# A change to a kernel

A Trainium2 kernel in raw Bass. Each change is traced through the code before it is run; then its result is given, and at the end why.

## The inputs

From the reference program:

~~~python
kernel_name = 'mk_conv_preact_d4_conv_nchw1024_r2_3c9fa2'
~~~

The reference program's inputs, by name, type and shape:

~~~text
x: float32 [8, 512, 32, 32]
L0_conv_conv_w: float32 [512, 537]
L0_conv_conv_b: float32 [512]
L1_conv_in_proj_w: float32 [1536, 512]
L1_conv_in_proj_b: float32 [1536]
L1_conv_dw_w: float32 [512, 1, 3]
L1_conv_dw_b: float32 [512]
L1_conv_dbc_w: float32 [34, 512]
L1_conv_dbc_b: float32 [34]
L1_conv_A_log: float32 [2, 8]
L1_conv_Dparam: float32 [2]
L1_conv_mobius: float32 [2, 4]
L1_conv_out_proj_w: float32 [512, 512]
L1_conv_out_proj_b: float32 [512]
L2_conv_weight: float32 [512, 512]
L2_conv_bias: float32 [512, 1]
L3_conv_weight: float32 [512, 512]
L3_conv_bias: float32 [512, 1]
~~~

## The kernel

This version passes the check below. Parts that the changes do not touch are left out, as marked.

~~~python
from contextlib import ExitStack
import numpy as np
import concourse.bass as bass
from concourse import mybir
F32, F16, I32 = mybir.dt.float32, mybir.dt.float16, mybir.dt.int32
ALU, ACT, AX = mybir.AluOpType, mybir.ActivationFunctionType, mybir.AxisListType
P = 128
B, C, H, W = 8, 512, 32, 32
N = H * W
KC = C // P
HALF = 512
NT = N // P
S, HEADS = 8, 2
# ... lines 14 to 20 left out
WIN = 2 * P
PITCH = WIN + 4
# ... lines 23 to 71 left out
def build(nc, d):
    at, packed = constants()
    with ExitStack() as ctx:
# ... lines 75 to 78 left out
        w_hi = {"L0": sb("w0_hi", [P, KC, C], F16), "in": sb("win_hi", [P, KC, 3 * C], F16),
                "L2": sb("w2_hi", [P, KC, C], F16), "L3": sb("w3_hi", [P, KC, C], F16)}
        w_lo = {"L0": sb("w0_lo", [P, KC, C], F16), "in": sb("win_lo", [P, KC, 3 * C], F16),
                "L2": sb("w2_lo", [P, KC, C], F16), "L3": sb("w3_lo", [P, KC, C], F16)}
# ... lines 83 to 89 left out
        ident, upto, after, same8, after8 = map(const, ("ident", "upto", "after", "same8", "after8"))
        X = (sb("x_even", [P, KC, N]), sb("x_odd", [P, KC, N]))
        buf_a = sb("buf_a", [P, KC * N])
        buf_b = sb("buf_b", [P, KC * N + 16])
        gate = sb("gate", [P, KC, N])
# ... lines 95 to 109 left out
        par = sb("par", [P, 64])
# ... lines 111 to 120 left out
        a_hi, a_lo = pair(buf_a)
# ... lines 122 to 124 left out
        conv_in = buf_b[:, 0:KC * (N + 2)].rearrange("p (b n) -> p b n", b=KC)
        conv_out = res[:, 2:4, :]
# ... lines 127 to 130 left out
        gram = rows[:, 0:NT * PITCH].rearrange("p (t w) -> p t w", t=NT)
# ... lines 132 to 149 left out
        ps = [ctx.enter_context(nc.psum_tensor(f"bank{i}", [P, HALF], F32)) for i in range(8)]
# ... lines 151 to 154 left out
        gram_ps = lambda t: ps[gram_bank[t // 2]][:, (t % 2) * WIN:(t % 2 + 1) * WIN]
# ... lines 156 to 167 left out
        d_score = [nc.dram_tensor(f"d_score{h}", (P, NT), F32, kind="Internal").ap() for h in range(HEADS)]
        d_y = [nc.dram_tensor(f"d_y{h}", (N, DH), F32, kind="Internal").ap() for h in range(HEADS)]
        B0, BIN, BCONV, BOUT, BL2, BL3, TAP, WMAX, SCL, INV = 0, 4, 16, 20, 24, 28, 32, 44, 48, 52
        WI = {"L0": 0, "in": 1, "L2": 2, "L3": 3}
# ... lines 172 to 182 left out
        per = dict(x_in=16 * KC, early_in=16 * KC, x_out=16 * KC,
                   gram_mm=NT, gram_d=NT, norm_t=1, norm_max=2, norm_pow=2, norm_row=1, norm_out=16, norm_in=16, norm_m=2, gram_ev=NT,
# ... lines 185 to 192 left out
                   y_out0=64, y_out1=64, y_in00=8 * NT, y_in01=8 * NT, y_in10=8 * NT, y_in11=8 * NT, yt_mm=2 * KC, y_gate=2 * KC, y_res=2 * KC, silu2=8)
        for g in range(4):
# ... lines 195 to 201 stand in the diff
                eng.wait_ge(s[name], m * per[name] + n)
        def images(eng, image):
# ... lines 204 to 217 left out
        def in_unit_at(q):
            part, u = divmod(q, 8)
            return (part,) + half_of(u)
        def is_first(m):
            return isinstance(m, int) and m == 0
        block = ctx.enter_context(nc.Block())
        wsrc = {"L0": (d["w0t"], C), "in": (d["wint"], 3 * C), "L2": (d["w2t"], C), "L3": (d["w3t"], C)}
        flat = lambda t: t[:, :, :].rearrange("p k n -> p (k n)")
        spare = flat(X[1])
        stage = {"L0": spare[:, 0:KC * C], "L2": spare[:, 0:KC * C], "L3": spare[:, KC * C:2 * KC * C]}
        in_stage = [flat(gate)[:, 0:3 * C], flat(gate)[:, 3 * C:6 * C], buf_b[:, 0:3 * C], buf_b[:, 3 * C:6 * C]]
        wchunks = {}
        for name in ("L0", "L2", "L3"):
            wchunks[name] = [(k, stage[name][:, k * C:(k + 1) * C]) for k in range(KC)]
# ... lines 232 to 238 stand in the diff
        rank_sum = sb("rank_sum", [P, HEADS * NT])
        wmax = sb("wmax", [P, 17])
        @block.sync
        def _(eng):
            def weights(name):
                src, n = wsrc[name]
                for k, v in wchunks[name]:
                    eng.dma_start(v, src[k * P:(k + 1) * P, :]).then_inc(s["w_in_" + name], 16)
            for k in range(KC):
                eng.dma_start(X[0][:, k, :], d["x"][0, k * P:(k + 1) * P, :]).then_inc(s["x_in"], 16)
# ... lines 249 to 252 left out
            weights("in")
            eng.wait_ge(s["pad_zero"], 1)
# ... lines 255 to 269 stand in the diff
                def band_in(pair):
                    wait(eng, f"gram_out{pair}", m, 16)
# ... lines 272 to 274 left out
                def norms_around():
                    wait(eng, "norm_row", m, 1)
                    eng.dma_start(d_norm[0, REACH:REACH + N].rearrange("(t p) -> t p", t=NT), norm_row).then_inc(s["norm_out"], 16)
# ... lines 278 to 280 left out
                for pair in range(NT // 2):
                    wait(eng, "gram_ev", m, 2 * pair + 2)
                    eng.dma_start(d_gram[2 * pair:2 * pair + 2].rearrange("t p w -> p t w"),
                                  gram[:, 2 * pair:2 * pair + 2, :]).then_inc(s[f"gram_out{pair}"], 16)
# ... lines 285 to 291 left out
                    norms_around()
            def image(m, z, last=False):
# ... lines 294 to 300 stand in the diff
                    wait(eng, "gn_raw0", m + 1, 4)
                    early(2)
# ... lines 303 to 311 left out
                if not last:
                    wait(eng, "y_mm", m, 4 * HEADS)
                    for k in range(KC):
                        eng.dma_start(X[1 - z][:, k, :], d["x"][bass.ds(m + 1, 1), k * P:(k + 1) * P, :].rearrange("a p n -> (a p) n")).then_inc(s["x_in"], 16)
                    correlation(m + 1)
                for k in range(KC):
# ... lines 318 to 323 stand in the diff
        def _(eng):
            eng.memset(corr_stage, 0.0).then_inc(s["w_corrz"], 1)
# ... lines 326 to 328 left out
            def rstd(m, g):
                wait(eng, f"gn_var{g}", m, 3)
                eng.tensor_tensor(st[g][:, :, 4], st[g][:, :, 3], minus_half.broadcast_to([P, KC]), ALU.pow).then_inc(s[f"gn_rstd{g}"], 1)
# ... lines 332 to 345 left out
            def l0_add(m, z, u):
                o, c = half_of(u)
                wait(eng, "l0_evac", m, u + 1)
                eng.tensor_tensor(X[z][:, o, c], X[z][:, o, c], tmp[:, u % 3, :], ALU.add).then_inc(s["l0_add_pool"], 1)
# ... lines 350 to 352 left out
            def image(m, z, last=False):
                first = is_first(m)
                if first:
                    eng.wait_ge(s["w_lo_in"], KC)
# ... lines 357 to 359 left out
                eng.memset(conv_in[:, :, 0:N + 2:N + 1], 0.0).then_inc(s["conv_pad"], 1)
                l0_added(eng, m, 7)
                eng.nop(nofuse=True)
                eng.memset(hst, 0.0).then_inc(s["h_zero"], 1)
                wait(eng, "row_ready", m, 1)
# ... lines 365 to 371 stand in the diff
                        eng.nop(nofuse=True)
                    for t in range(NT):
# ... lines 374 to 389 left out
                diagonal(0)
# ... lines 391 to 396 stand in the diff
                    pads(m + 1)
                    rstd(m, 2)
                    norms(m + 1)
                    rstd(m, 3)
# ... lines 401 to 409 left out
            def in_low(n):
                k, v = wchunks["in"][n]
# ... lines 412 to 424 stand in the diff
        def _(eng):
            act = eng.activation
            eng.dma_start(cst[:, :], d["cst"]).then_inc(s["cst_in"], 16)
            eng.dma_start(mob[:, 0:8], d["mob"].broadcast_to([P, 8])).then_inc(s["mob_in"], 16)
            for name, col, n in (("b0", B0, 4), ("bin", BIN, 12), ("bconv", BCONV, 4), ("bout", BOUT, 4),
                                 ("bl2", BL2, 4), ("bl3", BL3, 4)):
                eng.dma_start(par[:, col:col + n], d[name]).then_inc(s["par_in"], 16)
            eng.dma_start(par[:, TAP:TAP + 3 * KC], d["taps"]).then_inc(s["par_in"], 16)
            eng.dma_start(bdbc_sb[:, :], d["bdbc"].broadcast_to([P, HEADS * J])).then_inc(s["par_in"], 16)
            eng.dma_start(mob[:, 24:40], d["alog"].broadcast_to([P, 16])).then_inc(s["a_in"], 16)
            eng.dma_start(par[:, 56:58], d["dpar"].broadcast_to([P, 2])).then_inc(s["a_in"], 16)
# ... lines 436 to 439 left out
            scale = lambda name: par[:, SCL + WI[name]:SCL + WI[name] + 1]
            def l0_weights():
# ... lines 442 to 447 stand in the diff
                return par[:, INV + WI[name]:INV + WI[name] + 1]
            def normalize(m, g, k, x, by_chunk=False):
                if k == 0 or by_chunk:
                    wait(eng, f"gn_bias{g}", m, k + 1 if by_chunk else 1)
                if k == 0 and g == 0:
                    wait(eng, "x_in", m, per["x_in"])
                if k == 0 and g == 2:
                    wait(eng, "y_out0", m, 64)
                    wait(eng, "y_out1", m, 64)
                act((a_hi if g == 3 and by_chunk else gn_hi_of[g])[:, k, :], x[:, k, :], ACT.Identity, bias=st[g][:, k, 5:6], scale=st[g][:, k, 4:5]).then_inc(s[f"gn_hi{g}"], 1)
                if k >= 2:
                    wait(eng, f"gn_split{g}", m, k - 1)
                act(normed[:, k % 2, :], x[:, k, :], ACT.Identity, bias=st[g][:, k, 5:6], scale=st[g][:, k, 4:5]).then_inc(s[f"gn_norm{g}"], 1)
            def in_weights(n):
                eng.wait_ge(s["w_scl"], 8)
                k, v = wchunks["in"][n]
                act(v, v, ACT.Copy, scale=scale("in")).then_inc(s["w_sc_in"], 1)
                eng.wait_ge(s["w_sc_in"], n + 1)
                act(w_hi["in"][:, k, :], v, ACT.Copy).then_inc(s["w_hi_in"], 1)
# ... lines 467 to 474 left out
            def l0_evac(m, u):
                o, _ = half_of(u)
                wait(eng, "l0_done", m, u + 1)
                if u >= 3:
                    l0_added(eng, m, u - 3)
                act(tmp[:, u % 3, :], ps[l0_bank[u]][:, :], ACT.Relu, bias=par[:, B0 + o:B0 + o + 1], scale=inv("L0")).then_inc(s["l0_evac"], 1)
            def out_evac(m, u):
                o, _ = out_unit_of(u)
                wait(eng, "out_done", m, u + 1)
                if u >= 3:
                    wait(eng, "out_add", m, u - 2)
                act(tmp[:, u % 3, :], ps[out_bank[u]][:, :], ACT.Silu, bias=par[:, BOUT + o:BOUT + o + 1]).then_inc(s["out_evac"], 1)
            def in_evac(m, q):
                part, o, c = in_unit_at(q)
                wait(eng, "in_done", m, q + 1)
                if part == 0:
                    dst = conv_in[:, o, 1 + c.start:1 + c.stop]
                else:
                    dst = (gate, res)[part - 1][:, o, c]
# ... lines 494 to 507 left out
            def image(m, z, last=False):
                first = is_first(m)
                pfac, qfac, pT, qT = scratch(z)
                wait(eng, "conv_pad", m, 1)
                fill = iter(range(24))
# ... lines 513 to 528 stand in the diff
                wait(eng, "sp_dve", m, 1)
                act(sm[:, 4, :], sm[:, 3, :], ACT.Exp, scale=-1.0).then_inc(s["sp_act"], 1)
# ... lines 531 to 548 left out
                def scan_factors(h):
                    for half in range(2):
                        wait(eng, "fac_tp", m, 4 * h + half + 1)
                        act(pT[:, half * HALF:(half + 1) * HALF], ps[factor_bank[h][0] + half][:, :], ACT.Copy,
                            scale=const("keep")[:, h:h + 1]).then_inc(s["fac_ptq"], 1)
# ... lines 554 to 574 left out
                filler(3)
# ... lines 576 to 582 stand in the diff
                    for u in range(3):
                        out_evac(m, u)
                    normalize(m + 1, 0, 3, X[1 - z])
# ... lines 586 to 612 left out
            for k in range(KC):
                normalize(0, 0, k, X[0])
            l0_weights()
            eng.wait_ge(s["a_in"], 64)
# ... lines 617 to 634 stand in the diff
        @block.vector
        def _(eng):
            TT, TS, STT = eng.tensor_tensor, eng.tensor_scalar, eng.scalar_tensor_tensor
# ... lines 638 to 656 left out
            def score_step(n):
                eng.wait_ge(s["p_score"], 5 + 2 * n)
                for h in range(HEADS):
# ... lines 660 to 690 left out
                    ins.then_inc(s["p_score"], 1)
            def maxima(name, views, col):
                eng.wait_ge(s["w_in_" + name], 16 * KC if name != "L0" else 16 * (KC + 3))
# ... lines 694 to 704 stand in the diff
                eng.tensor_copy(par[:, SCL + first:SCL + first + n], ps[7][:, 0:n]).then_inc(s["w_scl"], 1)
                eng.wait_ge(s["w_scl"], 4 * rnd + 1)
                TS(scl, scl, 0x7F800000, None, ALU.bitwise_and).then_inc(s["w_scl"], 1)
                eng.wait_ge(s["w_scl"], 4 * rnd + 2)
                TS(invs, scl, float(14 << 23), float(-(13 << 23)), ALU.max, ALU.add).then_inc(s["w_scl"], 1)
                eng.wait_ge(s["w_scl"], 4 * rnd + 3)
                TS(scl, invs, -1.0, float(254 << 23), ALU.mult, ALU.add).then_inc(s["w_scl"], 1)
                eng.wait_ge(s["w_scl"], 4 * rnd + 4)
            def low(name, k, v):
                return STT(w_lo[name][:, k, :], v, par[:, SCL + WI[name]:SCL + WI[name] + 1], w_hi[name][:, k, :],
                           ALU.mult, ALU.subtract)
            def stats(m, g, k, half, x):
                eng.bn_stats(bn[g][:, k, half, :], x[:, k, half * HALF:(half + 1) * HALF]).then_inc(s[f"gn_raw{g}"], 1)
            def aggregate(m, g, k, raw=None):
                wait(eng, f"gn_raw{g}", m, 3 * k + 2 if raw is None else raw)
                eng.nop(nofuse=True)
                eng.bn_aggr(st[g][:, k, 0:2], bn[g][:, k, :, :]).then_inc(s[f"gn_raw{g}"], 1)
# ... lines 722 to 753 left out
            def variance(m, g):
                mean, second, sq, var = (st[g][:, :, j] for j in range(4))
                wait(eng, f"gn_sum{g}", m, 1)
                eng.tensor_copy(st[g][:, :, 0:2], gn_ps[g]).then_inc(s[f"gn_var{g}"], 1)
                wait(eng, f"gn_var{g}", m, 1)
                TT(sq, mean, mean, ALU.mult).then_inc(s[f"gn_var{g}"], 1)
                wait(eng, f"gn_var{g}", m, 2)
                STT(var, second, EPS, sq, ALU.add, ALU.subtract).then_inc(s[f"gn_var{g}"], 1)
                if g >= 2:
                    TT(mean, mean, shift[:, g - 2, :], ALU.add).then_inc(s[f"gn_var{g}"], 1)
            def bias(m, g):
                if g >= 2:
                    wait(eng, f"gn_var{g}", m, 4)
                wait(eng, f"gn_rstd{g}", m, 1)
                STT(st[g][:, :, 5], st[g][:, :, 0], -1.0, st[g][:, :, 4], ALU.mult, ALU.mult).then_inc(s[f"gn_bias{g}"], 1)
            def split(m, g, k, last=False):
                wait(eng, f"gn_hi{g}", m, k + 1)
                wait(eng, f"gn_norm{g}", m, k + 1)
                hi, lo = (a_hi, a_lo) if g == 3 and last else (gn_hi_of[g], gn_lo_of[g])
                TT(lo[:, k, :], normed[:, k % 2, :], hi[:, k, :], ALU.subtract).then_inc(s[f"gn_split{g}"], 1)
            def input_stats(m, z):
                wait(eng, "x_in", m, per["x_in"])
                for k in range(KC):
                    stats(m, 0, k, 0, X[z])
                    stats(m, 0, k, 1, X[z])
                    if k:
                        aggregate(m, 0, k - 1)
                aggregate(m, 0, KC - 1)
                moments(m, 0)
# ... lines 783 to 789 stand in the diff
                if part:
                    for k in range(KC):
                        aggregate(m, 0, k, 8 + k)
            input_stats(0, 0)
            score_factors()
            variance(0, 0)
            maxima("L0", L0_VIEWS[0:2], 0)
            bias(0, 0)
# ... lines 798 to 812 stand in the diff
            def in_scales():
                eng.wait_ge(s["w_max"], 9)
                eng.tensor_reduce(par[:, 44:45], wmax[:, 5:9], AX.X, ALU.max).then_inc(s["w_maxc"], 1)
                scales(1, 1, 1)
            def rest_scales():
                eng.wait_ge(s["w_max"], 17)
                eng.tensor_reduce(par[:, 44:46], wmax[:, 9:17].rearrange("p (w k) -> p w k", k=KC), AX.X, ALU.max).then_inc(s["w_maxc"], 1)
                scales(2, 2, 2)
            def rest_lows():
                for name in ("L2", "L3"):
                    for n, (k, v) in enumerate(wchunks[name]):
                        eng.wait_ge(s["w_hi_" + name], n + 1)
                        low(name, k, v).then_inc(s["w_lo_rest"], 1)
            def small_factors():
                eng.wait_ge(s["par_in"], 16 * 8)
                eng.wait_ge(s["a_exp"], 2)
                TT(shift[:, 0, :], par[:, BL2:BL2 + KC], par[:, BL3:BL3 + KC], ALU.add)
                eng.tensor_copy(shift[:, 1, :], par[:, BL3:BL3 + KC])
                TS(amat[:, :, :], amat[:, :, :], -1.0, None, ALU.mult)
# ... lines 832 to 866 stand in the diff
                    eng.tensor_reduce(own, counts[:, :, NT * h:NT * h + NT].rearrange("p a q -> p q a"), AX.X, ALU.add).then_inc(s["p_count"], 1)
                    assert c + 1 == CMP_STEPS * (h + 1)
                    eng.wait_ge(s["p_count"], c + 1)
                    eng.tensor_copy(rank[:, h, :], own).then_inc(s["p_rank"], 1)
            rank_order = iter([(h, t) for h in range(HEADS) for t in range(NT)])
            def ranks(n):
                for _ in range(n):
                    rank_step(*next(rank_order))
            def gram_evac(m, t):
                a, z = (64 if t == 0 else 0), (WIN - 64 if t == NT - 1 else WIN)
                wait(eng, "gram_mm", m, (t | 1) + 1)
                eng.tensor_copy(gram[:, t, 2 + a:2 + z], gram_ps(t)[:, a:z]).then_inc(s["gram_ev"], 1)
            def diagonal_of(m, t):
                wait(eng, "gram_ev", m, t + 1)
                if t >= 2:
                    wait(eng, "gram_d", m, t - 1)
                eng.tensor_tensor_reduce(diag_room[:, t % 2, :], gram[:, t, 2 + 64:2 + 64 + P], ident, 1.0, 0.0,
                                         ALU.mult, ALU.add, square[:, 0, t:t + 1]).then_inc(s["gram_d"], 1)
# ... lines 885 to 891 left out
            def corr_factors(m):
# ... lines 893 to 907 left out
            def l0_unit(m, z, u):
                o, c = half_of(u)
                if u % 2:
                    wait(eng, "l0_evac", m, u + 1)
                    TT(X[z][:, o, c], X[z][:, o, c], tmp[:, u % 3, :], ALU.add).then_inc(s["l0_add_dve"], 1)
                    stats(m, 1, o, 0, X[z])
                    wait(eng, "l0_add_dve", m, o + 1)
                    eng.nop(nofuse=True)
                    stats(m, 1, o, 1, X[z])
                else:
                    wait(eng, "l0_add_pool", m, o + 1)
# ... lines 919 to 926 left out
            def add_unit(m, z, u, stage):
                o, c = half_of(u)
                wait(eng, f"l{stage}_done", m, u + 1)
                STT(X[z][:, o, c], ps[(l2_bank if stage == 2 else l3_bank)[u]][:, :], par[:, INV + stage:INV + stage + 1],
                    X[z][:, o, c], ALU.mult, ALU.add).then_inc(s[f"l{stage}_add"], 1)
            def l2_stats(m, z, u):
                wait(eng, "l2_add", m, u + 1)
                eng.nop(nofuse=True)
                stats(m, 3, u // 2, u % 2, X[z])
            def image(m, z, last=False):
                first = is_first(m)
                for k in range(KC):
# ... lines 939 to 959 stand in the diff
                for h in range(HEADS):
                    ins = TT(rows4[:, h, :, DH:ROW], ps[0][:, 0:NT * HEADS * J].rearrange("p (t h j) -> p h t j", t=NT, h=HEADS)[:, h],
                             bdbc_sb[:, h * J:(h + 1) * J].unsqueeze(1).broadcast_to([P, NT, J]), ALU.add)
# ... lines 963 to 966 left out
                STT(v(3), pre, -1.0, pre, ALU.mult, ALU.max).then_inc(s["sp_dve"], 1)
# ... lines 968 to 983 left out
                STT(pre, pre, 0.0, v(6), ALU.max, ALU.add).then_inc(s["sp_dve"], 1)
                wait(eng, "sp_dve", m, 10)
                for h in range(HEADS):
                    ins = TT(rows4[:, h, :, DH + 1:DH + 1 + S], rows4[:, h, :, DH + 1:DH + 1 + S],
# ... lines 988 to 1005 stand in the diff
                scan_states(m, 1)
                def gated(n, k, half):
                    wait(eng, "yt_mm", m, n + 1)
                    wait(eng, "silu2", m, 8)
                    wait(eng, "in_evac", m, 16 + 2 * k + 2)
                    c = slice(half * HALF, (half + 1) * HALF)
                    TT(gate[:, k, c], ps[yt_bank[k][half]][:, :], gate[:, k, c], ALU.mult).then_inc(s["y_gate"], 1)
                    wait(eng, "y_gate", m, n + 1)
                    TT(gate[:, k, c], gate[:, k, c], res[:, k, c], ALU.add).then_inc(s["y_res"], 1)
                gated(0, 0, 0)
# ... lines 1016 to 1037 stand in the diff
                    if u > KC + 1:
                        aggregate(m, 2, u - KC - 2, u)
# ... lines 1040 to 1129 left out
            def scan_masks(m, h):
                dt, _, cst_c = scan_columns(h)
# ... lines 1132 to 1142 left out
            def scan_factors(m, h, z):
                _, wgt, cst_c = scan_columns(h)
                pfac, qfac, _, _ = scratch(z)
# ... lines 1146 to 1149 left out
                def exponents(n):
                    dst, lo, cols = ((pfac, 0, P), (qfac, P, P), (arg8[:, :, :].rearrange("p a s -> p (a s)"), 2 * P, 64))[n]
# ... lines 1152 to 1177 left out
            def scan_states(m, h):
# ... lines 1179 to 1184 left out
                for c in range(NT - 1):
# ... lines 1186 to 1191 left out
                    else:
                        wait(eng, "h_st", m, 7 * h + c)
                        STT(hst[hp, c, :], hst[hp, c - 1, :], gam[:, h, c:c + 1], inc, ALU.mult, ALU.add).then_inc(s["h_st"], 1)
                wait(eng, "fac_diag", m, h + 1)
                for half in range(2):
                    wait(eng, "mm_m", m, 2 * h + half + 1)
# ... lines 1198 to 1246 stand in the diff
            def mm(out, lhsT, rhs, start, stop, **kw):
                return eng.matmul(out, lhsT, rhs, start=start, stop=stop, skip_group_check=True, **kw)
            eng.wait_ge(s["cst_in"], 16)
            def exchange(rnd, n):
                eng.wait_ge(s["w_maxc"], rnd + 1)
                eng.transpose(ps[7][0:n, 0:P], par[:, WMAX:WMAX + n], ident).then_inc(s["w_maxt"], 1)
                eng.wait_ge(s["w_maxr"], 2 * rnd + 2)
                mm(ps[7][:, 0:n], const("ones")[0:n, :], par[0:n, WMAX:WMAX + n], True, True).then_inc(s["w_maxb"], 1)
            def gn_sum(m, g):
                wait(eng, f"gn_stat{g}", m, per[f"gn_stat{g}"])
                mm(gn_ps[g], const("group_mean"), st[g][:, :, 0:2], True, True).then_inc(s[f"gn_sum{g}"], 1)
            def chunk_sum(m, g, k):
# ... lines 1259 to 1261 left out
                mm(gn_ps[g][:, k, :], const("group_mean"), st[g][:, k, 0:2], True, True).then_inc(s[f"gn_sum{g}"], 1)
            def passes(wname, col, g, k, c, bank, start, stop, last=False):
                oc = slice(col * P, (col + 1) * P)
                his, los = (a_hi, a_lo) if g == 3 and last else (gn_hi_of[g], gn_lo_of[g])
                a = ((w_hi[wname], his), (w_hi[wname], los), (w_lo[wname], his))
                for n, (w, v) in enumerate(a):
# ... lines 1268 to 1273 stand in the diff
                    tok, win = slice(t * P, (t + 1) * P), slice(t * P - 64 + a, t * P - 64 + z)
                    for k in range(KC):
                        for n, (l, r) in enumerate(((a_hi, a_hi), (a_hi, a_lo), (a_lo, a_hi))):
                            ins = mm(gram_ps(t)[:, a:z], l[:, k, tok], r[:, k, win], k == 0 and n == 0, k == KC - 1 and n == 2)
                    ins.then_inc(s["gram_mm"], 1)
# ... lines 1279 to 1283 left out
            def shifts_to_rows(m, half):
                if half == 0:
                    wait(eng, "gram_ev", m, NT)
                    wait(eng, "corr_msk", m, 1)
                    wait(eng, "gram_pad", m, 5)
                else:
                    wait(eng, "corr_lo", m, 1)
                for t in range(4):
                    ins = eng.transpose(shift_ps[0:96, t * P:(t + 1) * P],
                                        corr3[:, 4 * half + t].rearrange("p a k -> p (a k)"), ident)
                ins.then_inc(s["corr_t"], 1)
# ... lines 1295 to 1298 left out
            def l0_corr(m, u):
                o, c = half_of(u)
                wait(eng, "corr_lo", m, u % 2 + 1)
                mm(ps[l0_bank[u]][:, :], w_corr[0:96, o * P:(o + 1) * P], corr[0:96, c], False, True).then_inc(s["l0_done"], 1)
# ... lines 1303 to 1328 left out
            def image(m, z, last=False):
                first = is_first(m)
                pfac, qfac, pT, qT = scratch(z)
                def in_step(q, k):
                    part, o, c = in_unit_at(q)
                    if k == 0:
                        if q < 5 and q != 2 and not first:
                            wait(eng, "l3_add", m - 1, (3, 4, 0, 6, 7)[q])
                        elif 10 <= q < 14:
                            wait(eng, "tok_ev", m, 3 if q < 12 else 4)
                        elif q > 4:
# ... lines 1340 to 1345 stand in the diff
                steps = iter([(q, k) for q in range(24) for k in range(KC)])
                def piece(n):
                    for _ in range(n):
# ... lines 1349 to 1356 stand in the diff
                    if first and k == 0:
                        eng.wait_ge(s["rest_in"], 32)
                    if k == 0:
                        wait(eng, "in_evac", m, 2)
                        if not first:
                            wait(eng, "l3_add", m - 1, 8)
                    if k == 1:
                        wait(eng, "in_evac", m, 3)
# ... lines 1365 to 1375 left out
                    ins.then_inc(s["tok_mm"], 1)
# ... lines 1377 to 1380 left out
                filler(1)
                tokens(1)
                filler(2)
                tokens(2)
# ... lines 1385 to 1391 stand in the diff
                    wait(eng, "fac_mv", m, 4 * h + 4)
# ... lines 1393 to 1500 left out
                wait(eng, "in_evac", m, 24)
# ... lines 1502 to 1504 left out
                y_chunk(3, 0)
# ... lines 1506 to 1511 stand in the diff
                wait(eng, "y_res", m, 6)
# ... lines 1513 to 1566 left out
                def l3_bank_ready(u):
                    if last:
                        wait(eng, "l2_add", m, (5, 6, 7, 8, 3, 4, 0, 0)[u])
                    elif u < 6:
                        wait(eng, "l0_evac", m + 1, u + 3)
                    if u >= 6:
                        wait(eng, "l3_add", m, u - 5)
                layer(m, 3, l3_bank_ready, after_second=None if last else lambda: gn_sum(m + 1, 1), last=last)
            gn_sum(0, 0)
# ... lines 1576 to 1601 stand in the diff
def kernel(**inputs):
# ... lines 1603 to 1605 left out
    _, packed = constants()
# ... lines 1607 to 1635 left out
~~~

## The check

Each version is built for the chip and then run in the instruction-level simulator with its race detector on. The run must end, and the outputs must be finite and agree with the reference within bounds. A version can fail by a data race, a semaphore race, a deadlock, NaN or inf, wrong values, a read of memory that it has not written, or a refusal by the build. The simulator fills memory that was never written with NaN and refuses most reads of bytes that still belong to an earlier tile.

## Change 1, to the kernel above

~~~diff
--- before.py
+++ after.py
@@ -195,7 +195,7 @@
             offset = 1 if g >= 2 else 0
             per |= {f"gn_raw{g}": 3 * KC, f"gn_stat{g}": 2 + offset, f"gn_sum{g}": 1, f"gn_var{g}": 3 + offset, f"gn_rstd{g}": 1,
                     f"gn_bias{g}": 1, f"gn_hi{g}": KC, f"gn_norm{g}": KC, f"gn_split{g}": KC}
-        CMP_STEPS = 3 * NT + 2 * NT - 2 + 1
+        CMP_STEPS = 3 + 2 * NT - 1 + 1
         SCORES = 5 + 2 * 14
         def wait(eng, name, m, n):
             if n:
@@ -232,7 +232,7 @@
         wchunks["in"] = [(k, in_stage[k]) for k in range(KC)]
         corr_stage = spare[:, KC * C:KC * C + C]
         score_rows = [res[:, h, :] for h in range(HEADS)]
-        cmp_room = flat(gate)[:, 6 * C:6 * C + N // 2 + 2 * P]
+        cmp_room = flat(gate)[:, 6 * C:6 * C + N // 2]
         score_col = md8[:, 0:HEADS * NT]
         counts = sm[:, 0:3, :]
         mob = sb("mob", [P, 40])
@@ -255,15 +255,6 @@
             eng.dma_start(bass.AP(d_norm.tensor, d_norm.offset, [[N + REACH, 2], [1, REACH]]), zero_pad).then_inc(s["pad_out"], 16)
             eng.dma_start(w_dbc[:, :, :], d["wdbct"].rearrange("(k p) o -> p k o", p=P)).then_inc(s["rest_in"], 16)
             eng.dma_start(w_out[:, :, :], d["woutt"].rearrange("(k p) o -> p k o", p=P)).then_inc(s["rest_in"], 16)
-            eng.wait_ge(s["p_score"], SCORES)
-            for h in range(HEADS):
-                eng.dma_start(d_score[h], score_col[:, NT * h:NT * h + NT]).then_inc(s["score_out"], 16)
-            eng.wait_ge(s["score_out"], 16 * HEADS)
-            for h in range(HEADS):
-                eng.dma_start(score_rows[h], d_score[h].rearrange("p q -> (p q)").unsqueeze(0).broadcast_to([P, N])).then_inc(s[f"score_in{h}"], 16)
-            eng.wait_ge(s["w_lo_L0"], KC + 1)
-            weights("L2")
-            weights("L3")
             eng.wait_ge(s["pad_out"], 16)
             def correlation(m):
                 wait(eng, "gram_pad", m, 5)
@@ -294,7 +285,7 @@
                 first = is_first(m)
                 def early(k):
                     eng.dma_start(normed[:, k % 2, :], d["x"][bass.ds(m + 1, 1), k * P:(k + 1) * P, :].rearrange("a p n -> (a p) n")).then_inc(s["early_in"], 16)
-                if not last:
+                if not (first or last):
                     wait(eng, "gn_split1", m, KC)
                     early(0)
                     early(1)
@@ -318,6 +309,15 @@
                     wait(eng, "l3_add", m, 2 * k + 2)
                     eng.dma_start(d["out"][bass.ds(m, 1), k * P:(k + 1) * P, :].rearrange("a p n -> (a p) n"), X[z][:, k, :]).then_inc(s["x_out"], 16)
             correlation(0)
+            eng.wait_ge(s["p_score"], SCORES)
+            for h in range(HEADS):
+                eng.dma_start(d_score[h], score_col[:, NT * h:NT * h + NT]).then_inc(s["score_out"], 16)
+            eng.wait_ge(s["score_out"], 16 * HEADS)
+            for h in range(HEADS):
+                eng.dma_start(score_rows[h], d_score[h].rearrange("p q -> (p q)").unsqueeze(0).broadcast_to([P, N])).then_inc(s[f"score_in{h}"], 16)
+            eng.wait_ge(s["w_lo_L0"], KC + 1)
+            weights("L2")
+            weights("L3")
             images(eng, image)
             eng.wait_ge(s["x_out"], B * per["x_out"])
         @block.gpsimd
@@ -365,7 +365,7 @@
                 wait(eng, "tok_ev", m, KC)
                 eng.nop(nofuse=True)
                 for h in range(HEADS):
-                    if h and not last:
+                    if h and not (first or last):
                         rstd(m + 1, 0)
                     if first:
                         eng.wait_ge(s["p_rank"], h + 1)
@@ -391,6 +391,8 @@
                 diagonal(1)
                 gather(0)
                 gather(1)
+                if first:
+                    rstd(m + 1, 0)
                 if not last:
                     wait(eng, "yt_mm", m, 2 * KC)
                     eng.nop(nofuse=True)
@@ -412,13 +414,13 @@
                 eng.wait_ge(s["w_hi_in"], n + 1)
                 eng.tensor_tensor(w_lo["in"][:, k, :], v, w_hi["in"][:, k, :], ALU.subtract).then_inc(s["w_lo_in"], 1)
             in_low(0)
+            l0_add(0, 0, 0)
             in_low(1)
-            l0_add(0, 0, 0)
+            l0_add(0, 0, 2)
             in_low(2)
-            l0_add(0, 0, 2)
-            in_low(3)
             l0_add(0, 0, 4)
             l0_add(0, 0, 6)
+            in_low(3)
             rstd(0, 1)
             images(eng, image)
         @block.scalar
@@ -442,6 +444,10 @@
                 eng.wait_ge(s["w_scl"], 4)
                 for k, v in wchunks["L0"]:
                     act(w_hi["L0"][:, k, :], v, ACT.Copy, scale=scale("L0")).then_inc(s["w_hi_L0"], 1)
+                for t in range(NT):
+                    a, z = (64 if t == 0 else 0), (WIN - 64 if t == NT - 1 else WIN)
+                    wait(eng, "gram_mm", 0, (t | 1) + 1)
+                    act(gram[:, t, 2 + a:2 + z], gram_ps(t)[:, a:z], ACT.Copy).then_inc(s["gram_ev"], 1)
                 for r in range(3):
                     act(w_corr[32 * r:32 * r + 32, :], corr_stage[32 * r:32 * r + 32, :], ACT.Copy, scale=par[32 * r:32 * r + 32, SCL:SCL + 1]).then_inc(s["w_hi_L0"], 1)
             def inv(name):
@@ -513,16 +519,30 @@
                 def filler(n):
                     for _ in range(n):
                         in_evac(m, next(fill))
-                filler(3)
+                def first_tap(k):
+                    if first:
+                        wait(eng, "in_evac", m, 2 * k + 2)
+                        if k >= 2:
+                            wait(eng, "tok_mm", m, k - 1)
+                        mid = par[:, TAP + 3 * k + 1:TAP + 3 * k + 2]
+                        act(conv_out[:, k % 2, :], conv_in[:, k, 1:N + 1], ACT.Identity, bias=par[:, BCONV + k:BCONV + k + 1],
+                            scale=mid).then_inc(s["conv_mac"], 1)
+                filler(2)
+                first_tap(0)
+                filler(1)
                 conv_silu(m, 0)
-                filler(2)
+                filler(1)
+                first_tap(1)
+                filler(1)
                 conv_silu(m, 1)
                 tok_evac(m, 0)
                 filler(1)
+                first_tap(2)
                 tok_evac(m, 1)
                 filler(1)
                 conv_silu(m, 2)
                 filler(1)
+                first_tap(3)
                 conv_silu(m, 3)
                 tok_evac(m, 2)
                 filler(1)
@@ -576,7 +596,14 @@
                 for j in range(4):
                     scan_y(1, j)
                 filler(1)
-                if not last:
+                if first:
+                    for u in range(8):
+                        if 3 <= u < 7:
+                            normalize(m + 1, 0, u - 3, X[1 - z])
+                        out_evac(m, u)
+                    for k in range(KC):
+                        normalize(m, 2, k, X[z])
+                elif not last:
                     normalize(m + 1, 0, 0, X[1 - z])
                     normalize(m + 1, 0, 1, X[1 - z])
                     normalize(m + 1, 0, 2, X[1 - z])
@@ -617,18 +644,20 @@
             act(amat[:, :, :].rearrange("p h s -> p (h s)"), mob[:, 24:40], ACT.Exp).then_inc(s["a_exp"], 1)
             act(a_col[:, :], a_col[:, :], ACT.Exp).then_inc(s["a_exp"], 1)
             in_weights(0)
-            in_weights(1)
             shifts_copy(0, 0)
             shifts_copy(0, 1)
             eng.wait_ge(s["par_in"], 16 * 8)
             l0_evac(0, 0)
             l0_evac(0, 1)
-            in_weights(2)
+            in_weights(1)
             l0_evac(0, 2)
             l0_evac(0, 3)
+            in_weights(2)
+            l0_evac(0, 4)
+            l0_evac(0, 5)
             in_weights(3)
-            for u in range(4, 8):
-                l0_evac(0, u)
+            l0_evac(0, 6)
+            l0_evac(0, 7)
             for k in range(KC):
                 normalize(0, 1, k, X[0])
             images(eng, image)
@@ -694,11 +723,13 @@
                 for n, v in enumerate(views):
                     ins = eng.tensor_reduce(wmax[:, col + n:col + n + 1], v, AX.X, ALU.max, apply_absolute_value=True)
                     ins.then_inc(s["w_max"], 1)
-            def scales(first, n, rnd):
+            def scales(first, n, rnd, between=None):
                 eng.wait_ge(s["w_maxt"], rnd + 1)
                 eng.tensor_reduce(par[0:n, 62:63], ps[7][0:n, 0:P], AX.X, ALU.max).then_inc(s["w_maxr"], 1)
                 eng.wait_ge(s["w_maxr"], 2 * rnd + 1)
                 TS(par[0:n, WMAX:WMAX + n], ident[0:n, 0:n], par[0:n, 62:63], None, ALU.mult).then_inc(s["w_maxr"], 1)
+                if between:
+                    between()
                 eng.wait_ge(s["w_maxb"], rnd + 1)
                 scl = par[:, SCL + first:SCL + first + n].bitcast(I32)
                 invs = par[:, INV + first:INV + first + n].bitcast(I32)
@@ -783,7 +814,7 @@
             L0_VIEWS = [v for _, v in wchunks["L0"]] + [corr_stage]
             IN_VIEWS = [v for _, v in wchunks["in"]]
             def early_stats(m, part):
-                wait(eng, "early_in", m - 1, 32 * (part + 1))
+                wait(eng, "early_in", m - 2, 32 * (part + 1))
                 for k in (2 * part, 2 * part + 1):
                     for half in range(2):
                         eng.bn_stats(bn[0][:, k, half, :], normed[:, k % 2, half * HALF:(half + 1) * HALF]).then_inc(s["gn_raw0"], 1)
@@ -798,15 +829,17 @@
             maxima("L0", L0_VIEWS[2:5], 2)
             eng.wait_ge(s["w_max"], 5)
             eng.tensor_reduce(par[:, 44:45], wmax[:, 0:5], AX.X, ALU.max).then_inc(s["w_maxc"], 1)
-            scales(0, 1, 0)
-            for k in range(KC):
-                split(0, 0, k)
-                for n in range(4 * k, min(4 * k + 4, 14)):
-                    score_step(n)
-            def low_l0():
-                for n, (k, v) in enumerate(wchunks["L0"]):
-                    eng.wait_ge(s["w_hi_L0"], n + 1)
-                    low("L0", k, v).then_inc(s["w_lo_L0"], 1)
+            scales(0, 1, 0, lambda: split(0, 0, 0))
+            split(0, 0, 1)
+            score_step(0)
+            score_step(1)
+            split(0, 0, 2)
+            score_step(2)
+            split(0, 0, 3)
+            for n, (k, v) in enumerate(wchunks["L0"]):
+                eng.wait_ge(s["w_hi_L0"], n + 1)
+                low("L0", k, v).then_inc(s["w_lo_L0"], 1)
+            def corr_weight_low():
                 eng.wait_ge(s["w_hi_L0"], KC + 3)
                 STT(w_corr[64:96, :], corr_stage[64:96, :], par[64:96, SCL:SCL + 1], w_corr[64:96, :],
                     ALU.mult, ALU.subtract).then_inc(s["w_lo_L0"], 1)
@@ -832,35 +865,32 @@
                 TS(a_col[:, :], a_col[:, :], -1.0, None, ALU.mult)
                 for h in range(HEADS):
                     TS(deq8[:, h, :], const("eq8"), par[:, 56 + h:57 + h], None, ALU.mult)
-            cmp_row = cmp_room[:, 0:N // 2].bitcast(F16).rearrange("p (n t) -> p n t", t=NT)
-            cmp_tile = cmp_room[:, N // 2:].rearrange("p (b n) -> p b n", b=2)
+            cmp_row = cmp_room.bitcast(F16).rearrange("p (n t) -> p n t", t=NT)
             def rank_step(h, t):
-                c = CMP_STEPS * h + 5 * t - (1 if t else 0)
+                c = CMP_STEPS * h + (2 * t + 2 if t else 0)
+                own = score_col[:, NT * h:NT * h + NT]
+                row_scores = score_rows[h].rearrange("p (n q) -> p n q", q=NT)
                 if h == 0 and t == 0:
                     eng.memset(counts, 0.0).then_inc(s["p_zero"], 1)
                     eng.wait_ge(s["p_zero"], 1)
+                if c:
+                    eng.wait_ge(s["p_count"], c)
                 if t == 0:
                     eng.wait_ge(s[f"score_in{h}"], 16)
-                row_scores = score_rows[h].rearrange("p (n q) -> p n q", q=NT)
+                    TT(cmp_row, row_scores, own.unsqueeze(1).broadcast_to([P, P, NT]), ALU.is_equal).then_inc(s["p_count"], 1)
+                    eng.wait_ge(s["p_count"], c + 1)
+                    TT(cmp_row, cmp_row, after.unsqueeze(2).broadcast_to([P, P, NT]), ALU.mult).then_inc(s["p_count"], 1)
+                    eng.wait_ge(s["p_count"], c + 2)
+                    eng.tensor_reduce(counts[:, 2, NT * h:NT * h + NT], cmp_row.rearrange("p n t -> p t n"), AX.X, ALU.add).then_inc(s["p_count"], 1)
+                    eng.wait_ge(s["p_count"], c + 3)
+                    c += 3
                 q = NT * h + t
-                own = score_col[:, q:q + 1]
-                tile = row_scores[:, :, t]
-                if c:
-                    eng.wait_ge(s["p_count"], c)
-                STT(cmp_tile[:, 0, :], tile, own, after, ALU.is_equal, ALU.mult).then_inc(s["p_count"], 1)
-                c += 1
-                for a, (start, n, op) in enumerate(((0, t, ALU.is_le), (t + 1, NT - 1 - t, ALU.is_lt))):
+                for a, (start, n, op) in enumerate(((0, t, ALU.is_le), (t, NT - t, ALU.is_lt))):
                     if n > 0:
                         others = row_scores[:, :, start:start + n]
-                        TS(cmp_row[:, :, start:start + n], others, own, 0.0, op, ALU.add,
+                        TS(cmp_row[:, :, start:start + n], others, own[:, t:t + 1], 0.0, op, ALU.add,
                            counts[:, a, q:q + 1]).then_inc(s["p_count"], 1)
                         c += 1
-                eng.wait_ge(s["p_count"], c)
-                STT(cmp_tile[:, 1, :], tile, own, cmp_tile[:, 0, :], ALU.is_lt, ALU.add).then_inc(s["p_count"], 1)
-                c += 1
-                eng.wait_ge(s["p_count"], c)
-                eng.tensor_reduce(counts[:, 2, q:q + 1], cmp_tile[:, 1, :], AX.X, ALU.add).then_inc(s["p_count"], 1)
-                c += 1
                 if t == NT - 1:
                     eng.wait_ge(s["p_count"], c)
                     own = rank_sum[:, NT * h:NT * h + NT]
@@ -939,21 +969,22 @@
                     if first and k == 1:
                         rest_scales()
                     if first:
-                        ranks((1, 1, 1, 2)[k])
+                        ranks((1, 2, 2, 2)[k])
                     wait(eng, "in_evac", m, 2 * k + 2)
                     wait(eng, "conv_pad", m, 1)
                     if k >= 2:
                         wait(eng, "tok_mm", m, k - 1)
                     src, dst = conv_in[:, k, :], conv_out[:, k % 2, :]
                     w = [par[:, TAP + 3 * k + j:TAP + 3 * k + j + 1] for j in range(3)]
-                    TS(dst, src[:, 1:N + 1], w[1], par[:, BCONV + k:BCONV + k + 1], ALU.mult, ALU.add).then_inc(s["conv_mac"], 1)
+                    if not first:
+                        TS(dst, src[:, 1:N + 1], w[1], par[:, BCONV + k:BCONV + k + 1], ALU.mult, ALU.add).then_inc(s["conv_mac"], 1)
                     wait(eng, "conv_mac", m, 3 * k + 1)
                     STT(dst, src[:, 0:N], w[0], dst, ALU.mult, ALU.add).then_inc(s["conv_mac"], 1)
                     wait(eng, "conv_mac", m, 3 * k + 2)
                     STT(dst, src[:, 2:N + 2], w[2], dst, ALU.mult, ALU.add).then_inc(s["conv_mac"], 1)
                 if first:
                     ranks(1)
-                if not last:
+                if not (first or last):
                     early_stats(m + 1, 0)
                 wait(eng, "dbc_mm", m, 1)
                 dbc = rows4[:, :, :, DH:ROW]
@@ -988,18 +1019,20 @@
                              rows4[:, h, :, DH].unsqueeze(2).broadcast_to([P, NT, S]), ALU.mult)
                 ins.then_inc(s["row_ready"], 1)
                 if first:
-                    ranks(7)
-                    rest_lows()
-                if not last:
+                    ranks(8)
+                if not (first or last):
                     early_stats(m + 1, 1)
                     moments(m + 1, 0)
                     variance(m + 1, 0)
                 scan_masks(m, 0)
-                if not first:
+                if first:
+                    rest_lows()
+                    eng.wait_ge(s["w_lo_rest"], 2 * KC)
+                else:
                     eng.wait_ge(s["x_out"], m * per["x_out"])
                 scan_factors(m, 0, z)
                 scan_masks(m, 1)
-                if not last:
+                if not (first or last):
                     bias(m + 1, 0)
                 scan_states(m, 0)
                 scan_factors(m, 1, z)
@@ -1016,22 +1049,30 @@
                 gated(1, 0, 1)
                 gated(2, 1, 0)
                 gated(3, 1, 1)
+                if first:
+                    input_stats(m + 1, 1 - z)
                 gated(4, 2, 0)
                 gated(5, 3, 0)
-                if not last:
+                if first:
+                    variance(m + 1, 0)
+                elif not last:
                     split(m + 1, 0, 0)
                 gated(6, 2, 1)
                 gated(7, 3, 1)
-                if not last:
+                if first:
+                    bias(m + 1, 0)
+                elif not last:
                     split(m + 1, 0, 1)
                 if last:
                     last_layers(m, z)
                     return
                 for u in range(8):
                     out_unit(m, z, u)
-                    if u == 0:
+                    if first and 2 < u < 7:
+                        split(m + 1, 0, u - 3)
+                    if u == 0 and not first:
                         split(m + 1, 0, 2)
-                    if u == 2:
+                    if u == 2 and not first:
                         split(m + 1, 0, 3)
                     if u and u < 7:
                         out_stats(m, z, u - 1)
@@ -1198,49 +1239,40 @@
                     c = slice(half * HALF, (half + 1) * HALF)
                     TT(mmat[:, c], ps[3 + half][:, :], diag[:, c], ALU.add).then_inc(s["m_ev"], 1)
             for t in range(NT):
-                gram_evac(0, t)
-                if t:
-                    diagonal_of(0, t - 1)
-                if t == 1:
-                    low_l0()
-                    maxima("in", IN_VIEWS[0:1], 5)
-                if t == 3:
-                    maxima("in", IN_VIEWS[1:2], 6)
-                if t == 5:
+                diagonal_of(0, t)
+                if t == 4:
                     largest(0, 0)
-                    maxima("in", IN_VIEWS[2:3], 7)
-            diagonal_of(0, NT - 1)
             largest(0, 1)
-            maxima("in", IN_VIEWS[3:4], 8)
+            for n in range(3, 7):
+                score_step(n)
+            maxima("in", IN_VIEWS[0:1], 5)
+            corr_weight_low()
             norms_out(0)
+            maxima("in", IN_VIEWS[1:4], 6)
             in_scales()
+            corr_factors(0)
             small_factors()
-            ranks(1)
-            maxima("L2", [v for _, v in wchunks["L2"]], 9)
-            ranks(1)
-            corr_factors(0)
+            for n in range(7, 10):
+                score_step(n)
             corr_low(0, 0)
             corr_low(0, 1)
-            l0_unit(0, 0, 0)
-            l0_unit(0, 0, 1)
-            maxima("L3", [v for _, v in wchunks["L3"]], 13)
-            l0_unit(0, 0, 2)
-            l0_unit(0, 0, 3)
-            aggregate(0, 1, 0)
-            l0_unit(0, 0, 4)
-            l0_unit(0, 0, 5)
-            aggregate(0, 1, 1)
-            l0_unit(0, 0, 6)
-            l0_unit(0, 0, 7)
-            aggregate(0, 1, 2)
+            for n in range(10, 14):
+                score_step(n)
+            for u in range(8):
+                l0_unit(0, 0, u)
+                if u % 2 and u > 1:
+                    aggregate(0, 1, u // 2 - 1)
             aggregate(0, 1, KC - 1)
             moments(0, 1)
             variance(0, 1)
             bias(0, 1)
-            for k in range(KC):
-                split(0, 1, k)
-                if k == 0:
-                    ranks(1)
+            maxima("L2", [v for _, v in wchunks["L2"]], 9)
+            split(0, 1, 0)
+            maxima("L3", [v for _, v in wchunks["L3"]][0:2], 13)
+            split(0, 1, 1)
+            maxima("L3", [v for _, v in wchunks["L3"]][2:4], 15)
+            split(0, 1, 2)
+            split(0, 1, 3)
             images(eng, image)
         @block.tensor
         def _(eng):
@@ -1268,6 +1300,17 @@
                     ins = mm(ps[bank][:, :], w[:, k, oc], v[:, k, c], start and n == 0, stop and n == 2)
                 return ins
             def gram_of(m, between=None):
+                if is_first(m):
+                    for k in range(KC):
+                        wait(eng, "gn_split0", m, k + 1)
+                        for t in range(NT):
+                            a, z = (64 if t == 0 else 0), (WIN - 64 if t == NT - 1 else WIN)
+                            tok, win = slice(t * P, (t + 1) * P), slice(t * P - 64 + a, t * P - 64 + z)
+                            for n, (l, r) in enumerate(((a_hi, a_hi), (a_hi, a_lo), (a_lo, a_hi))):
+                                ins = mm(gram_ps(t)[:, a:z], l[:, k, tok], r[:, k, win], k == 0 and n == 0 and t % 2 == 0, k == KC - 1 and n == 2)
+                            if k == KC - 1:
+                                ins.then_inc(s["gram_mm"], 1)
+                    return
                 wait(eng, "gn_split0", m, KC)
                 for t in range(NT):
                     a, z = (64 if t == 0 else 0), (WIN - 64 if t == NT - 1 else WIN)
@@ -1340,6 +1383,8 @@
                             wait(eng, "in_evac", m, max(p for p in range(q) if in_bank[p] == in_bank[q]) + 1)
                     if q == 0:
                         wait(eng, "gn_split1", m, k + 1)
+                        if first:
+                            eng.wait_ge(s["w_lo_in"], k + 1)
                     ins = passes("in", (0, 2, 1)[part] * KC + o, 1, k, c, in_bank[q], k == 0, k == KC - 1)
                     if k == KC - 1:
                         ins.then_inc(s["in_done"], 1)
@@ -1349,8 +1394,6 @@
                         in_step(*next(steps))
                 def filler(n):
                     piece(KC * n)
-                if first:
-                    eng.wait_ge(s["w_lo_in"], KC)
                 filler(1)
                 def tokens(k):
                     wait(eng, "conv_act", m, k + 1)
@@ -1385,7 +1428,7 @@
                 filler(1)
                 tokens(3)
                 filler(5)
-                if not last:
+                if not (first or last):
                     gn_sum(m + 1, 0)
                 filler(4)
                 def scan_sums(h):
@@ -1506,6 +1549,8 @@
                 wait(eng, "y_res", m, 4)
                 out_part(4, 0)
                 out_part(4, 1)
+                if first:
+                    gn_sum(m + 1, 0)
                 wait(eng, "y_res", m, 5)
                 out_part(0, 2)
                 out_part(1, 2)
@@ -1576,26 +1621,30 @@
             exchange(0, 1)
             eng.wait_ge(s["w_scl"], 1)
             gram_of(0)
-            eng.wait_ge(s["w_lo_L0"], KC + 1)
+            eng.wait_ge(s["w_lo_L0"], KC)
             l0_main(0)
             wait(eng, "gram_ev", 0, 2)
             l0_main(1)
             norm_rows(0)
-            exchange(1, 1)
             wait(eng, "gram_ev", 0, 4)
             l0_main(2)
             wait(eng, "gram_ev", 0, 6)
             l0_main(3)
+            exchange(1, 1)
             l0_main(4)
+            shifts_to_rows(0, 0)
             l0_main(5)
-            shifts_to_rows(0, 0)
             shifts_to_rows(0, 1)
-            for u in range(6):
-                l0_corr(0, u)
+            eng.wait_ge(s["w_lo_L0"], KC + 1)
+            l0_corr(0, 0)
+            l0_corr(0, 1)
             for u in (6, 7):
                 wait(eng, "l0_evac", 0, u - 5)
                 l0_main(u)
-                l0_corr(0, u)
+                l0_corr(0, 2 * u - 10)
+                l0_corr(0, 2 * u - 9)
+            l0_corr(0, 6)
+            l0_corr(0, 7)
             gn_sum(0, 1)
             images(eng, image)
     return nc
~~~

### Trace

1. Hunks in order.
- `CMP_STEPS` becomes 3+2·NT-1+1; `cmp_room` shrinks to N//2 words of `gate`.
- Sync: score DMAs and the L2/L3 loads move behind `correlation(0)`; early loads skip the first image.
- Pool: `rstd(m+1,0)` moves in the first image; `in_low` and `l0_add` are interleaved anew.
- ACT: first gram evacuation, first conv tap, first-image out/normalize order, `in_weights` order.
- DVE: `between` in `scales`, `early_stats` base `m - 2`, spread score steps, split lows, new `rank_step`, new rank distribution, later `rest_lows`, full `input_stats` for image 1, new prologue.
- PE: k-outer gram for image 0, per-k `w_lo_in` wait, moved `gn_sum(m+1,0)`, moved `exchange(1,1)`, shifts and corrections.

2. Rank counts, NT=8. t=0 gives 3 tie instructions plus one TS (n=0 is skipped for a=0), so 4; `2*t+2` at t=1 is 4. Each later t adds 2: t=2 starts at 6, t=7 at 16 and ends at 18. `assert c + 1 == CMP_STEPS*(h+1)` gives 19 = 3+16-1+1. For h=1 the start is 19, ending at 37, and 38 matches.

3. Is the rank still the same number? Tiles below t use `is_le`, tiles from t onward `is_lt`, now including tile t. Ties within a tile come from `is_equal` times `after`, reduced over n into `counts[:, 2]`. The old `cmp_tile` sum had the same terms. `d_score` is flattened (p q), so `row_scores[:, n, q]` pairs with `own[q]` and `after[p, n]`. Products are 0 or 1 in F16 and the sum goes to `counts`. The three uses of `cmp_row` are separated by waits c+1, c+2, c+3; the two TS of one t write disjoint columns; the next t waits for c. 1024 F16 values fit 512 words exactly.

4. Rank calls: 1+2+2+2, then 1, then 8, total 16. Could the softplus scratch in `sm` destroy `counts` between ranks 8 and 9? The old split placed rank (1,0) before that code and its final sum after it, so a write there would already have spoilt a count. Now h=1 starts wholly afterwards; the zeroed columns have to survive, as `counts[:, 0, 8]` had to before.

5. ACT evacuates gram 0. Image 0's matmuls run k outside t. Only even t at k=0, n=0 has start, which clears the bank's bits; the odd tile then meets clear bits in its own columns and overwrites, which the Trainium skill's PSUM page gives as a valid form for groups with disjoint columns. No later start enters those banks in this loop. `gram_mm` rises only at k=3 in order of t, and ACT waits `(t | 1) + 1`: 2,2,4,4,...,8, so both tiles of a bank are finished before a read. `diagonal_of` waits `gram_ev` t+1. PE reuse follows `gram_ev` 2, 4, 6 as before.

6. Does the prologue close a cycle? `split(0,0,0)` sits before the `w_maxb` wait and needs only ACT. Splits 1 to 3 precede the lows. The lows need `w_hi_L0` 1..4, issued before ACT's gram waits. PE needs `gn_split0` 1..4, then `w_lo_L0` 4. ACT then gives `w_hi_L0` 7, DVE `corr_weight_low` gives 5. `norm_rows` on PE stands before `exchange(1,1)`, so `norms_out` can proceed to `in_scales`. `w_max` is 5, 6, 9 there. No cycle in the printed waits.

7. `exchange(1,1)` writes `ps[7]` after l0 units 0..3 are open. Could one live in bank 7? Formerly units 2 to 5 followed the exchange with no wait on DVE's late `ps[7]` reads, and units 0 and 1 were open beneath it. None of the six can be in bank 7. The shifts wait `corr_msk`, produced after `in_scales`, so those reads are over even if `shift_ps` shares the bank.

8. The l0 tail: corrections go 0,1, then main 6, 2,3, main 7, 4,5, 6,7, so `l0_done` still counts u in order. `l0_main(6)` waits evac 1, `l0_main(7)` evac 2. On ACT, evac 3 waits add 0; Pool runs `in_low(0)`, add 0, `in_low(1)`, add 2, `in_low(2)`, add 4, add 6, `in_low(3)`. `in_weights(1)` precedes evac 2, `in_weights(2)` precedes evac 4, `in_weights(3)` precedes evac 6: every Pool wait is fed. PE's q=0 waits `w_lo_in` 1..4, so later q are covered. Pool's pad write over the `buf_b` staging still waits `w_lo_in` KC.

9. Staging: L2 and L3 overwrite L0 and `corr_stage`. Sync waits `w_lo_L0` KC+1, whose last increment is the last `corr_stage` reader. `p_score` 33 needs steps 0..13: 3+4+3+4 = 14. DVE waits for L2/L3 only after all of them, and `correlation(0)` prints no need of scores. `w_max` reaches 9+4+2+2 = 17.

10. Conv tap: could ACT's increment of `conv_mac` for k+1 satisfy DVE's `3 * k + 2` of k? `first_tap(1)` stands behind `conv_silu(m, 0)`, tap 2 behind silu 1, tap 3 behind silu 2. Each silu must consume the finished chunk; its wait line is left out. With it, counts are 1,2,3 then 4, one source at a time. Fillers before the taps total 2, 4, 6, 8, exactly `2 * k + 2`. Slot reuse waits `tok_mm` 1 and 2, already implied by token evacuations of chunks 0 and 1. Scale and bias are [P,1] operands, legal for ACT.

11. `rest_lows` now reads X[1] after `scan_masks(m, 0)`; the wait `w_lo_rest` 2·KC stands before `scan_factors` writes its scratch.

12. Image 1 statistics: `input_stats(m+1)` waits `x_in`, whose loads wait `y_mm` 8, not any later gating. It adds 8+4 = 12 to `gn_raw0`, equal to `per`. PE's `gn_sum(m+1,0)` follows `y_res` 4 and `y_chunk(3, 0)`, so gated 4 and 5 are fed before `variance`. Pool issues both gathers before its `rstd` wait. First early use is image 2: `early_in` base (2-2) = 0, threshold 32 then 64, matching skipped loads.

13. ACT/DVE weave: normalize 0 at u=3, 1 at u=4, 2 at u=5 needs split 1 (after `out_unit(3)`, fed by evac 3), 3 at u=6 needs split 2 (after unit 4). Evac 7 needs `out_add` 5. It runs through. `normed` is overwritten by `normalize(m,2,0)` only after `gn_bias2`, which DVE issues after split 3.

14. Undecided places: the bank of `gn_ps[0]` beside open out groups, the scratch of `score_step` beside gram and correction data, and where PE calls `gram_of(m+1)` are in omitted lines. No printed line makes any of them fail.

15. Weighing. No printed count, bank or wait fails. The riskiest new access is ACT's `first_tap` write of `conv_out` with a shared `conv_mac`; the preceding `conv_silu` in ACT order and the `tok_mm` wait close it. Next is the moved `gn_sum`, whose bank is unseen. The forecast is a pass, with the residue on a PSUM or scratch alias.

Verdict before the run: it passes the check (chance of passing: 76 in 100).

### Result

The version passed the check. It also gave the right result on a Trainium2 chip.

## Why change 1 passed

A near version failed with a data race:

~~~text
RaceCondition: Single-core race (core 0)
WRITE(x_odd) without proper synchronization with prior op READ(x_odd) which is DVE instruction #225, but this WRITE is only synchronized with DVE instructions through #224.
Prior Instruction I-2915 : DVE TensorScalarPtr wait:S[w_hi_L2]>=1 out=[dt.float16@w2_lo_set:[[2048, 128], [1, 512]]] in=[dt.float32@x_odd_set:[[4096, 128], [1, 512]], dt.float32@par_set+50:[[64, 128], [1, 1]], dt.float16@w2_hi_set:[[2048, 128], [1, 512]]] op0=AluOpType.mult reverse0=False op1=AluOpType.subtract reverse1=False apply_transpose=False is_tensor_scalar_addr=False is_scalar_tensor_tensor=True is_tensor_tensor_scan=False negate_second_output=False  update:S[w_lo_rest]++1
[cut]
~~~

From that version to this one:

~~~diff
--- before.py
+++ after.py
@@ -1028,4 +1028,5 @@
                 if first:
                     rest_lows()
+                    eng.wait_ge(s["w_lo_rest"], 2 * KC)
                 else:
                     eng.wait_ge(s["x_out"], m * per["x_out"])
~~~

The deciding risk is the reuse of `x_odd`. `stage` puts the L2 and L3 weights in `spare`, which is `flat(X[1])`, and `rest_lows()` reads them there with eight `low(...)` instructions, each adding 1 to `w_lo_rest`. The first image's `scan_factors(m, 0, z)` follows, and its `scratch(z)` lies likely in the same idle buffer.

The near version lacked `eng.wait_ge(s["w_lo_rest"], 2 * KC)`. Its message names the reader: the `w2_lo` instruction that waits `S[w_hi_L2]>=1`, DVE #225, reading `x_odd`. The writer was ordered only through #224; the message does not name it, and it is likely a scratch write of the scan factors. With KC=4 the wait asks for 8, the total of both loops, so all eight reads are complete before DVE goes on.

In the kernel before the change, `early_stats`, `moments` and `variance(m + 1, 0)` stood between `rest_lows()` and the scan. Their waits on later DVE results are the likely protection; in the first image the change drops `early_stats`, moves the moments and the variance to a later place, and sets `rest_lows()` directly before the scan factors.

The rule comes from the message: a compute engine's write needs proper synchronization, such as a wait or an explicit drain, after an earlier compute instruction's read of the same bytes. The Trainium skill warns of missing same-engine waits for read-after-write.

The trace in hindsight. The forecast was right. Step 11 decided the place that the near version exposes: "the wait `w_lo_rest` 2·KC stands before `scan_factors` writes its scratch". Step 15 ranked `first_tap` as riskiest instead and omitted this wait. The recounts hold: 19 comparison steps per head, 16 ranks, 14 score steps, `p_score` 33, `w_max` 17, fillers 2, 4, 6, 8, and 12 for `gn_raw0`.

Step 4 on the `sm` scratch, step 7 on bank 7 and step 10 on `conv_silu` rest on left-out lines or inference. The pass settles for the simulator the doubts of step 14 on `gn_ps[0]`, the score scratch and `gram_of(m+1)`; the chip run gave the right result too.

To carry over. When a change skips or moves work that stood between the last reads of a staging buffer and its reuse as scratch, find the wait that now covers those reads, on the same engine too, and check that it covers all of them.
